# A change to a kernel

A Trainium2 kernel in raw Bass. Each change is traced through the code before it is run; then its result is given, and at the end why.

## The inputs

From the reference program:

~~~python
kernel_name = 'mk_prb_d2_jaxref_r8_00fd4c'
~~~

The reference program's inputs, by name, type and shape:

~~~text
L0_attn_query: float32 [2, 512, 256]
L0_attn_w_q: float32 [256, 2048]
L0_attn_b_q: float32 [2048]
L0_attn_w_k: float32 [256, 2048]
L0_attn_b_k: float32 [2048]
L0_attn_w_v: float32 [256, 2048]
L0_attn_b_v: float32 [2048]
L0_attn_w_o: float32 [2048, 256]
L0_attn_b_o: float32 [256]
L0_ffn_sim_matrix: float32 [256, 32]
L0_ffn_gates: float32 [32]
L0_ffn_w_q: float32 [32, 64, 256]
L0_ffn_w_k: float32 [32, 64, 256]
L0_ffn_w_v: float32 [32, 64, 256]
L0_ffn_o_weights: float32 [32, 64, 256]
L1_attn_Wq: float32 [256, 256]
L1_attn_bq: float32 [256]
L1_attn_Wk: float32 [256, 256]
L1_attn_bk: float32 [256]
L1_attn_Wv: float32 [256, 256]
L1_attn_bv: float32 [256]
L1_attn_Wo: float32 [256, 256]
L1_attn_bo: float32 [256]
L1_ffn_gate_weight: float32 [8, 256]
L1_ffn_gate_up_proj: float32 [8, 1024, 256]
L1_ffn_down_proj: float32 [8, 256, 512]
~~~

## The kernel

This version passes the check below. Parts that the changes do not touch are left out, as marked.

~~~python
from contextlib import ExitStack
import numpy as np
import concourse.bass as bass
from concourse import mybir
ALU = mybir.AluOpType
ACT = mybir.ActivationFunctionType
AX = mybir.AxisListType.X
F32 = mybir.dt.float32
F32R = mybir.dt.float32r
BF16 = mybir.dt.bfloat16
P = 128
EPS = 1e-5
# ... lines 13 to 18 left out
    return pe.matmul(out, a_lo, b_hi, start=False, stop=stop, **kw)
def build(nc, ins, out):
    x_in = ins["x"]
    T, D = x_in.shape
    B = 2
    S = T // B
    NT = T // P
    TS = S // P
    DC = D // P
    NH0 = ins["w_o0"].shape[0] * 2
    PAIRS = NH0 // 2
    E0, H0 = 32, 64
    EH = E0 * H0 // P
    NH1 = 16
    HD1 = D // NH1
    E1 = ins["w_gate_up"].shape[0]
    HALVES = ins["w_gate_up"].shape[1]
    SCALE0 = float(P) ** -0.5
    SCALE1 = float(HD1) ** -0.5
    SCORES = sum((q + 1) * P for q in range(TS))
    P_AT = [sum((j + 1) * P for j in range(q)) for q in range(TS)]
    Q_ORDER = [3, 2, 0, 1]
    T_GROUPS = [[0], [1, 3], [2]]
    T_AT, at = {}, 0
    for group in T_GROUPS:
        for kt in group:
            T_AT[kt] = at
            at += S - kt * P
    T_SPAN = [(T_AT[g[0]], sum(S - kt * P for kt in g)) for g in T_GROUPS]
    whole = ExitStack()
    def psum(name):
        return whole.enter_context(nc.psum_tensor(name, [P, 512], F32))
    banks = [psum(f"bank{n}") for n in range(8)]
    def sbuf(stack, name, shape, dt=F32):
        return stack.enter_context(nc.sbuf_tensor(name, shape, dt))
    def sem(name):
        return whole.enter_context(nc.semaphore(name))
    def wait_apart(eng, *waits):
        held = [(signal, v if isinstance(v, int) else eng.to_reg(v)) for signal, v in waits]
        eng.wait_ge(consts_done, 1)
        for signal, v in held:
            eng.wait_ge(signal, v)
    consts_done = sem("consts_done")
    xs = sbuf(whole, "x_rows", [P, NT, D])
    out_bias = sbuf(whole, "out_bias", [P, 2, D])
    xt_hi = sbuf(whole, "xnorm_T_hi", [P, DC, T], F32R)
    xt_lo = sbuf(whole, "xnorm_T_lo", [P, DC, T], F32R)
    ident = sbuf(whole, "ident", [P, P])
    ident_bf = sbuf(whole, "ident_bf", [P, P], BF16)
    mask_bf = sbuf(whole, "mask_bf", [P, P], BF16)
    ones = sbuf(whole, "ones", [P, P])
    zeros_bf = sbuf(whole, "zeros_bf", [P, 512], BF16)
    small = sbuf(whole, "biases", list(ins["biases"].shape))
    BQ0, BK0, BV0, BO0 = 0, NH0, 2 * NH0, 3 * NH0
    BQ1 = 3 * NH0 + DC
    BK1, BV1, BO1 = BQ1 + DC, BQ1 + 2 * DC, BQ1 + 3 * DC
    def layer_norm(tag):
        st = ExitStack()
        xn = sbuf(st, f"xnorm_{tag}", [P, NT, D])
        stats = sbuf(st, f"stats_{tag}", [P, NT, 6])
        mv = sbuf(st, f"mean_var_{tag}", [P, NT, 2])
        std = sbuf(st, f"std_{tag}", [P, NT, 2])
        stats_done = sem(f"stats_done_{tag}")
# ... lines 82 to 91 stand in the diff
                dve.bn_stats(stats[:, t, :], xs[:, t, :]).then_inc(stats_done, 1)
            for t in range(NT):
                dve.wait_ge(stats_done, t + 1)
                dve.bn_aggr(mv[:, t, :], stats[:, t, :]).then_inc(var_done, 1)
            dve.wait_ge(var_done, NT)
            dve.tensor_scalar(std[:, :, 0], mv[:, :, 1], EPS, None, ALU.add).then_inc(var_done, 1)
# ... lines 98 to 106 stand in the diff
                at = slice(b * S, (b + 1) * S)
                dve.tensor_tensor(xt_lo[:, c, at], banks[n][:, :], xt_hi[:, c, at].bitcast(F32),
                                  ALU.subtract).then_inc(lo_done, 1)
        def act_part(act):
            act.wait_ge(var_done, NT + 1)
            act.activation(std[:, :, 0], std[:, :, 0], ACT.Sqrt).then_inc(std_done, 1)
            for n in range(2 * DC):
                act.wait_ge(turned, n + 1)
                c, b = n // 2, n % 2
                act.activation(xt_hi[:, c, b * S:(b + 1) * S], banks[n][:, :], ACT.Copy).then_inc(hi_done, 1)
        def pe_part(pe):
            for n in range(2 * DC):
# ... lines 119 to 128 stand in the diff
            self.t_bank, self.slots = t_bank, len(pt_lo)
            self.probs = probs
            self.pt_hi = [sbuf(stack, f"probs_T_hi{k}_{tag}", [P, SCORES], F32R) for k in range(self.slots)]
            self.pt_lo = pt_lo
            self.neg_max = sbuf(stack, f"neg_max_{tag}", [P, 2, TS])
            self.row_sum = sbuf(stack, f"row_sum_{tag}", [P, 2, TS])
            self.recip = sbuf(stack, f"recip_{tag}", [P, 2, TS])
            self.scores_ready = sem(f"scores_ready_{tag}")
            self.max_ready = sem(f"max_ready_{tag}")
            self.probs_ready = sem(f"probs_ready_{tag}")
            self.recip_ready = sem(f"recip_ready_{tag}")
            self.norm_done = sem(f"norm_done_{tag}")
            self.t_ready = sem(f"t_ready_{tag}")
            self.t_high = sem(f"t_high_{tag}")
            self.t_low = sem(f"t_low_{tag}")
        def scores(self, pe, U, product):
            for n, group in enumerate(([3], [2, 0], [1])):
                if not (isinstance(U, int) and U == 0):
                    pe.wait_ge(self.probs_ready, 4 * U + (1, 3, 4)[n] - 4)
                for q in group:
                    region = SCORE_BANK[q]
                    product(pe, region, q)
                    mm = pe.matmul(region[:, q * P:(q + 1) * P], ident_bf[:, :], mask_bf[:, :],
                                   start=False, stop=True)
                mm.then_inc(self.scores_ready, 1)
        def turn(self, pe, U, u, n):
            if n == 0:
                pe.wait_ge(self.norm_done, 4 * U + 4)
            if n == 2 and self.t_bank[2] is self.t_bank[0]:
                pe.wait_ge(self.t_low, 3 * U + 1)
            at = 0
            for kt in T_GROUPS[n]:
                for q in range(kt, TS):
                    mm = pe.transpose(self.t_bank[n][:, at:at + P],
                                      self.probs[u % 2][:, P_AT[q] + kt * P:P_AT[q] + (kt + 1) * P], ident[:, :])
                    at += P
            mm.then_inc(self.t_ready, 1)
        def wait_pt(self, pe, U, kt):
            pe.wait_ge(self.t_low, 3 * U + {0: 1, 1: 2, 3: 2, 2: 3}[kt])
        def pt(self, u, kt):
            at = slice(T_AT[kt], T_AT[kt] + S - kt * P)
            return self.pt_hi[u % self.slots][:, at], self.pt_lo[u % self.slots][:, at]
        def exps(self, act, U, u):
            for n, q in enumerate(Q_ORDER):
                act.wait_ge(self.max_ready, 4 * U + (1, 3, 3, 4)[n])
                act.activation(self.probs[u % 2][:, P_AT[q]:P_AT[q] + (q + 1) * P], SCORE_BANK[q], ACT.Exp,
                               bias=self.neg_max[:, u % 2, q:q + 1], scale=1.0,
                               accum_out=self.row_sum[:, u % 2, q:q + 1]).then_inc(self.probs_ready, 1)
        def turned_high(self, act, U, u, n):
            at, w = T_SPAN[n]
            act.wait_ge(self.t_ready, 3 * U + n + 1)
            act.activation(self.pt_hi[u % self.slots][:, at:at + w], self.t_bank[n][:, 0:w], ACT.Copy)\
               .then_inc(self.t_high, 1)
        def maxima(self, dve, U, u):
            for n, q in enumerate(Q_ORDER):
                dve.wait_ge(self.scores_ready, 3 * U + (1, 2, 2, 3)[n])
                dve.tensor_reduce(self.neg_max[:, u % 2, q:q + 1], SCORE_BANK[q], AX, ALU.max, negate=True)\
                   .then_inc(self.max_ready, 1)
        def reciprocals(self, dve, U, u):
            for n in (1, 0):
                dve.wait_ge(self.probs_ready, 4 * U + (4 - 2 * n))
                dve.reciprocal(self.recip[:, u % 2, 2 * n:2 * n + 2], self.row_sum[:, u % 2, 2 * n:2 * n + 2])\
                   .then_inc(self.recip_ready, 1)
        def turned_low(self, dve, U, u, n):
            at, w = T_SPAN[n]
            dve.wait_ge(self.t_high, 3 * U + n + 1)
            dve.tensor_tensor(self.pt_lo[u % self.slots][:, at:at + w], self.t_bank[n][:, 0:w],
                              self.pt_hi[u % self.slots][:, at:at + w].bitcast(F32), ALU.subtract)\
               .then_inc(self.t_low, 1)
        def normalise(self, pool, U, u):
            for n, q in enumerate(Q_ORDER):
# ... lines 200 to 202 left out
                pool.tensor_scalar(row, row, self.recip[:, u % 2, q:q + 1], 1.0, ALU.mult, ALU.mult)\
# ... lines 204 to 251 left out
    o_low = sem("o_low")
    QK_USE = [2, 4, 10, 12]
    V_USE = [6, 14]
    OUT_USE = [8, 0]
    OUT_USE_LAST = [2, 0]
    HIGHS = 12
    QK_HIGH = [0, 2, 6, 8]
    V_HIGH = [4, 10]
    def pair_of(ap, j):
        return ap[j] if isinstance(j, int) else ap[bass.ds(j, 1)].rearrange("o p n -> (o p) n")
    def load_qk(sp, h, j):
        if not isinstance(j, int) or j:
            wait_apart(sp, (qk_split[h], 3 * j))
        sp.dma_start(qk_raw[:, h].rearrange("p c k n -> p (c k n)"), pair_of(ins["w_qk0"][h], j))\
          .then_inc(qk_loaded[h], 16)
    def load_v(sp, j):
        if not isinstance(j, int) or j:
            wait_apart(sp, (v_split, 2 * j))
        sp.dma_start(v_raw[:, :, :].rearrange("p c n -> p (c n)"), pair_of(ins["w_v0"], j))\
          .then_inc(v_loaded, 16)
    def load_o(sp, j):
        if not isinstance(j, int) or j:
            wait_apart(sp, (o_split, 2 * j))
        sp.dma_start(o_raw[:, :, :].rearrange("p h n -> p (h n)"), pair_of(ins["w_o0"], j))\
          .then_inc(o_loaded, 16)
    def split(pool, raw, parts, done, n):
        pool.tensor_scalar(parts[0], raw, 1.0, 1.0, ALU.mult, ALU.mult).then_inc(done, 1)
        pool.wait_ge(done, n + 1)
        pool.tensor_tensor(parts[1], raw, parts[0].bitcast(F32), ALU.subtract).then_inc(done, 1)
    def split_qk(pool, h, j, used):
        wait_apart(pool, (qk_loaded[h], 16 * (j + 1)), *([] if used is None else [(ring_full, used)]))
        for c in range(DC):
            mul = pool.tensor_scalar(qk_raw[:, h, c, 0, :], qk_raw[:, h, c, 0, :], SCALE0, 1.0,
                                     ALU.mult, ALU.mult)
        mul.then_inc(qk_split[h], 1)
        wait_apart(pool, (qk_split[h], 3 * j + 1))
        split(pool, qk_raw[:, h].rearrange("p c k n -> p (c k n)"),
              [w[:, h].rearrange("p c k n -> p (c k n)") for w in qk_w], qk_split[h], 3 * j + 1)
    def split_v(pool, j, used):
        wait_apart(pool, (v_loaded, 16 * (j + 1)), *([] if used is None else [(ring_full, used)]))
        split(pool, v_raw[:, :, :], [w[:, :, :] for w in v_w], v_split, 2 * j)
    def split_o(pool, j, used):
        wait_apart(pool, (o_loaded, 16 * (j + 1)), (ring_full, used))
        split(pool, o_raw[:, :, :], [w[:, :, :] for w in o_w], o_split, 2 * j)
    def bias_col(at, i, h):
        return small[:, bass.ds(2 * i + (at + h), 1)] if not isinstance(i, int) \
            else small[:, at + 2 * i + h:at + 2 * i + h + 1]
    def qk_product(pe, bank, u, k):
        h, b = u % 2, u // 2
        cols = slice(b * S, (b + 1) * S)
        for c in range(DC):
            mm = mm3(pe, bank[:, :], [w[:, h, c, k, :] for w in qk_w], (xt_hi[:, c, cols], xt_lo[:, c, cols]),
                     c == 0, c == DC - 1)
        return mm
    def qk_high(act, bank, u, k, j):
        return act.activation(qk_T[0][:, k, u, :], bank[:, :], ACT.Identity, bias=bias_col((BQ0, BK0)[k], j, u % 2))
    def qk_low(dve, bank, u, k, j):
        return dve.scalar_tensor_tensor(qk_T[1][:, k, u, :], bank[:, :], bias_col((BQ0, BK0)[k], j, u % 2),
                                        qk_T[0][:, k, u, :].bitcast(F32), ALU.add, ALU.subtract)
    loaded_x = [sem(f"loaded_x{t}") for t in range(2)]
    loaded_const = sem("loaded_const")
    loaded_sim = sem("loaded_sim")
    loaded_ident = sem("loaded_ident")
    loaded_sel = sem("loaded_sel")
# ... lines 316 to 322 stand in the diff
        sr = sbuf(st1, "seq_rep", [P, DC, B])
        sq = sbuf(st1, "squares", [P, DC, B + E0])
        sel_half = sbuf(st1, "sel_half", [E0, P])
        sel_tile = sbuf(st1, "sel_tile", [E0, EH])
        same_h = sbuf(st1, "same_h", [P, H0])
        mask = sbuf(st1, "after", [P, P])
        g = sbuf(st1, "gating", [B, 16, E0])
        gs = sbuf(st1, "gating_scalars", [B, 8])
        cmp1, cmp2 = (xn[0:B, k * TS:(k + 1) * TS, :].rearrange("b t d -> b (t d)")
                      .rearrange("b (e j) -> b e j", e=E0) for k in range(2))
        below = att.probs[0][0:B, 0:E0 * E0].rearrange("b (e j) -> b e j", e=E0)
        spread = raw[:, :, :].rearrange("p c n -> p (c n)").rearrange("p (t n) -> p t n", t=EH)
        wv_hi, wv_lo = (x[:, 0:D].rearrange("p (c m) -> p c m", c=DC) for x in (att.pt_hi[0], att.pt_lo[0]))
        wo_hi, wo_lo = (x[:, D:2 * D] for x in (att.pt_hi[0], att.pt_lo[0]))
        c_hi, c_lo = (x[:, :, :].rearrange("p h t -> p (h t)") for x in attn_T)
        r_T = sbuf(st1, "routing_T", [E0, B])
        r_spread = sbuf(st1, "routing_spread", [E0, EH, B])
        r_col = sbuf(st1, "routing_col", [P, EH, B])
        ev = sbuf(st1, "expert_v", [P, EH, D])
        eo = sbuf(st1, "expert_o", [P, EH, D])
        bias_scaled = sem("bias_scaled")
        rep_done = sem("rep_done")
        gate_step = sem("gate_step")
        sr_done = sem("sr_done")
        norms_done = sem("norms_done")
        gate_act = sem("gate_act")
        r_turned = sem("r_turned")
        r_sp_done = sem("r_sp_done")
        r_col_done = sem("r_col_done")
        spread_done = sem("spread_done")
        mixed = sem("mixed")
        mixed_hi = sem("mixed_hi")
        mixed_lo = sem("mixed_lo")
        comb = sem("comb")
        comb_hi = sem("comb_hi")
        comb_lo = sem("comb_lo")
        ffn_ready = sem("ffn_ready")
        biased = sem("biased")
        ffn_added = sem("ffn_added")
        FIRST_BANKS = [banks[n] for n in (6, 7, 0, 1, 2, 3)]
        with nc.Block() as block:
            @block.sync
            def _(sp):
                for n in range(2):
                    half = slice(n * TS, (n + 1) * TS)
                    sp.dma_start(xs[:, half, :], x_in[n * S:(n + 1) * S, :].rearrange("(t p) d -> p t d", p=P))\
                      .then_inc(loaded_x[n], 16)
                sp.dma_start(ident[:, :], ins["ident"]).then_inc(loaded_ident, 16)
                sp.dma_start(small[:, :], ins["biases"]).then_inc(loaded_const, 16)
                sp.dma_start(out_bias[:, :, :], ins["out_bias"]).then_inc(loaded_const, 16)
                for h in range(2):
                    load_qk(sp, h, 0)
                sp.dma_start(sm[:, :, :], ins["sim"].rearrange("(c p) e -> p c e", p=P)).then_inc(loaded_sim, 16)
                sp.dma_start(gates[:, :], ins["gates"]).then_inc(loaded_sim, 16)
                for tile, name in ((below, "below"), (sel_half[:, :], "sel_half"), (sel_tile[:, :], "sel_tile"),
                                   (same_h[:, :], "same_h"), (mask[:, :], "after")):
                    sp.dma_start(tile, ins[name]).then_inc(loaded_sel, 16)
                load_v(sp, 0)
                for n in range(2):
                    h = slice(n * EH // 2, (n + 1) * EH // 2)
                    sp.dma_start(ev[:, h, :], ins["expert_v"].rearrange("(t p) d -> p t d", p=P)[:, h, :])\
                      .then_inc(loaded_ev[n], 16)
                for n in range(2):
                    h = slice(n * EH // 2, (n + 1) * EH // 2)
                    sp.dma_start(eo[:, h, :], ins["expert_o"].rearrange("(t p) d -> p t d", p=P)[:, h, :])\
                      .then_inc(loaded_eo[n], 16)
                for h in range(2):
                    load_qk(sp, h, 1)
            @block.gpsimd
            def _(pool):
                pool.memset(ones[:, :], 1.0).then_inc(consts_done, 1)
# ... lines 394 to 399 stand in the diff
                pool.wait_ge(loaded_ident, 16)
                pool.tensor_scalar(ident_bf[:, :], ident[:, :], 1.0, 1.0, ALU.mult, ALU.mult)\
                    .then_inc(consts_done, 1)
                pool.wait_ge(loaded_sel, 80)
                pool.tensor_scalar(mask_bf[:, :], mask[:, :], MASKED, 1.0, ALU.mult, ALU.mult)\
# ... lines 405 to 411 stand in the diff
            def _(act):
                def high(n):
                    act.wait_ge(ring_full, n + 1)
                    qk_high(act, FIRST_BANKS[n % len(FIRST_BANKS)], n // 2, n % 2, 0).then_inc(ring_high, 1)
                ln_act(act)
                act.wait_ge(bias_scaled, 1)
                high(0)
                act.wait_ge(gate_step, 2)
                act.activation(g[:, 2, :], g[:, 1, :], ACT.Sqrt).then_inc(gate_act, 1)
                act.activation(gs[:, 1:2], gs[:, 0:1], ACT.Sqrt).then_inc(gate_act, 1)
                act.wait_ge(loaded_sim, 32)
                act.activation(g[:, 3, :], gates[:, :], ACT.Exp, scale=-1.0).then_inc(gate_act, 1)
                for n in range(1, len(FIRST_BANKS)):
                    high(n)
                act.wait_ge(gate_step, 20)
                act.activation(g[:, 14, :], g[:, 13, :], ACT.Exp, bias=gs[:, 4:5], scale=1.0,
                               accum_out=gs[:, 5:6]).then_inc(gate_act, 1)
                act.wait_ge(mixed, 1)
                act.activation(wv_hi[:, :, :], banks[4][:, 0:D].rearrange("p (c m) -> p c m", c=DC), ACT.Copy)\
                    .then_inc(mixed_hi, 1)
                act.wait_ge(mixed, 2)
                act.activation(wo_hi[:, :], banks[5][:, 0:D], ACT.Copy).then_inc(mixed_hi, 1)
                for n in range(len(FIRST_BANKS), 2 * UNITS):
                    high(n)
                for b in range(B):
                    act.wait_ge(comb, b + 1)
                    act.wait_ge(consts_done, 4)
                    act.activation(c_hi[b * H0:(b + 1) * H0, b * S:(b + 1) * S], banks[b][b * H0:(b + 1) * H0, :],
                                   ACT.Copy).then_inc(comb_hi, 1)
            @block.vector
            def _(dve):
                def low(n):
                    dve.wait_ge(ring_high, n + 1)
                    qk_low(dve, FIRST_BANKS[n % len(FIRST_BANKS)], n // 2, n % 2, 0).then_inc(ring_free, 1)
                ln_dve(dve, lambda e, t: e.wait_ge(loaded_x[t // TS], 16))
                dve.wait_ge(loaded_const, 32)
                for at, n, by in ((BQ0, NH0, SCALE0), (BQ1, DC, SCALE1)):
                    dve.tensor_scalar(small[:, at:at + n], small[:, at:at + n], by, None, ALU.mult)\
                       .then_inc(bias_scaled, 1)
                dve.wait_ge(rep_done, 1)
                dve.tensor_scalar(sr[:, :, :], banks[4][:, 0:DC * B].rearrange("p (c b) -> p c b", c=DC),
                                  1.0 / S, None, ALU.mult).then_inc(sr_done, 1)
                dve.wait_ge(sr_done, 1)
                dve.tensor_tensor(sq[:, :, 0:B], sr[:, :, :], sr[:, :, :], ALU.mult).then_inc(sr_done, 1)
                dve.wait_ge(loaded_sim, 32)
                dve.tensor_tensor(sq[:, :, B:], sm[:, :, :], sm[:, :, :], ALU.mult).then_inc(sr_done, 1)
                steps = [0]
                def link(ins_):
                    steps[0] += 1
                    ins_.then_inc(gate_step, 1)
                    dve.wait_ge(gate_step, steps[0])
                dve.wait_ge(norms_done, 1)
                nrm = banks[5]
                link(dve.tensor_copy(g[:, 1, :], nrm[0:B, E0:2 * E0]))
                link(dve.tensor_copy(gs[:, 0:1], nrm[0:B, 2 * E0:2 * E0 + 1]))
                dve.wait_ge(gate_act, 3)
                link(dve.reciprocal(g[:, 4, :], g[:, 2, :]))
                link(dve.reciprocal(gs[:, 2:3], gs[:, 1:2]))
                link(dve.tensor_scalar(g[:, 5, :], g[:, 3, :], 1.0, None, ALU.add))
                link(dve.reciprocal(g[:, 6, :], g[:, 5, :]))
                link(dve.scalar_tensor_tensor(g[:, 7, :], nrm[0:B, 0:E0], gs[:, 2:3], g[:, 4, :],
                                              ALU.mult, ALU.mult))
                link(dve.tensor_tensor(g[:, 8, :], g[:, 7, :], g[:, 6, :], ALU.subtract))
# ... lines 475 to 482 left out
                link(dve.tensor_tensor(cmp2[:, :, :], cmp2[:, :, :], below[:, :, :], ALU.mult))
# ... lines 484 to 487 left out
                link(dve.tensor_scalar(g[:, 0, :], g[:, 12, :], FLT_MAX, FLT_MAX, ALU.mult, ALU.subtract))
# ... lines 489 to 493 left out
                link(dve.scalar_tensor_tensor(g[:, 15, :], g[:, 14, :], gs[:, 6:7], g[:, 12, :],
                                              ALU.mult, ALU.mult))
# ... lines 496 to 499 left out
                dve.tensor_tensor(r_spread[:, :, :],
                                  r_T[:, :].rearrange("e (o b) -> e o b", o=1).to_broadcast([E0, EH, B]),
                                  sel_tile[:, :].rearrange("e (t o) -> e t o", o=1).to_broadcast([E0, EH, B]),
                                  ALU.mult).then_inc(r_sp_done, 1)
# ... lines 504 to 507 left out
                for n in range(2):
                    tiles, tb = slice(n * EH // 2, (n + 1) * EH // 2), EH // 2 * B
                    dve.tensor_tensor(spread[:, tiles, :].rearrange("p t (b h) -> p (t b) h", b=B),
                                      same_h[:, :].rearrange("p (o h) -> p o h", o=1).to_broadcast([P, tb, H0]),
                                      r_col[:, tiles, :].rearrange("p t (b o) -> p (t b) o", o=1)
                                      .to_broadcast([P, tb, H0]), ALU.mult).then_inc(spread_done, 1)
# ... lines 514 to 516 left out
                dve.tensor_tensor(wv_lo[:, :, :], banks[4][:, 0:D].rearrange("p (c m) -> p c m", c=DC),
                                  wv_hi[:, :, :].bitcast(F32), ALU.subtract).then_inc(mixed_lo, 1)
                dve.wait_ge(mixed_hi, 2)
                dve.tensor_tensor(wo_lo[:, :], banks[5][:, 0:D], wo_hi[:, :].bitcast(F32), ALU.subtract)\
# ... lines 521 to 523 left out
                for b in range(B):
                    dve.wait_ge(comb_hi, b + 1)
                    rows, cols = slice(b * H0, (b + 1) * H0), slice(b * S, (b + 1) * S)
                    dve.tensor_tensor(c_lo[rows, cols], banks[b][rows, :], c_hi[rows, cols].bitcast(F32),
                                      ALU.subtract).then_inc(comb_lo, 1)
                dve.wait_ge(biased, NT)
                for n in range(NT // 2):
                    dve.wait_ge(ffn_ready, n + 1)
                    rows = xs[:, 2 * n:2 * n + 2, :]
                    dve.tensor_tensor(rows, banks[4 + n][:, :].rearrange("p (t d) -> p t d", d=D), rows, ALU.add)\
                       .then_inc(ffn_added, 1)
            @block.tensor
            def _(pe):
# ... lines 537 to 544 left out
                ln_pe(pe)
                for c in range(DC):
                    for b in range(B):
                        for j in range(TS):
                            mm = pe.matmul(banks[4][:, c * B + b:c * B + b + 1],
                                           xn[:, b * TS + j, c * P:(c + 1) * P], ones[:, 0:1],
                                           start=(j == 0), stop=(j == TS - 1))
                mm.then_inc(rep_done, 1)
                pe.wait_ge(lo_done, 2 * DC)
# ... lines 554 to 600 left out
                for n in range(NT // 2):
# ... lines 602 to 606 left out
    with st2, nc.Block() as block:
        @block.sync
        def _(sp):
# ... lines 610 to 626 left out
        def _(pool):
# ... lines 628 to 646 left out
            pool.tensor_scalar(rw_hi[:, :, :], rw[:, :, :], 1.0, 1.0, ALU.mult, ALU.mult).then_inc(rw_split, 1)
            pool.tensor_scalar(al_hi[:, :], al[:, :], 1.0, 1.0, ALU.mult, ALU.mult).then_inc(al_split, 1)
            pool.wait_ge(loaded_raw1, 16)
            for c in range(DC):
                pool.tensor_scalar(raw[:, c, 0:D], raw[:, c, 0:D], SCALE1, 1.0, ALU.mult, ALU.mult)\
                    .then_inc(scaled1, 1)
            pool.wait_ge(rw_split, 1)
            pool.tensor_tensor(rw_lo[:, :, :], rw[:, :, :], rw_hi[:, :, :].bitcast(F32), ALU.subtract)\
                .then_inc(rw_split, 1)
            pool.wait_ge(scaled1, DC)
            for c in range(DC):
                pool.tensor_scalar(wqkv_hi[:, c, :], raw[:, c, :], 1.0, 1.0, ALU.mult, ALU.mult)\
                    .then_inc(split1, 1)
            pool.wait_ge(split1, DC)
            for c in range(DC):
                pool.tensor_tensor(wqkv_lo[:, c, :], raw[:, c, :], wqkv_hi[:, c, :].bitcast(F32), ALU.subtract)\
                    .then_inc(split1, 1)
            pool.wait_ge(al_split, 1)
            pool.tensor_tensor(al_lo[:, :], al[:, :], al_hi[:, :].bitcast(F32), ALU.subtract)\
# ... lines 666 to 674 left out
        def _(pe):
# ... lines 676 to 684 left out
            def project_v(b, j, r):
                pe.wait_ge(v_split, 2 * j + 2)
                for k in range(2):
                    take(r + k)
                    for n in range(2):
                        t = b * TS + 2 * k + n
                        rows = slice(t * P, (t + 1) * P)
                        for c in range(DC):
                            mm = mm3(pe, R_BANK[k][:, n * 2 * P:(n + 1) * 2 * P],
                                     (xt_hi[:, c, rows], xt_lo[:, c, rows]), [w[:, c, :] for w in v_w],
# ... lines 695 to 757 left out
        def _(act):
# ... lines 759 to 795 left out
        def _(dve):
# ... lines 797 to 799 left out
            def low_v(b, n, k):
                dve.wait_ge(ring_high, n + 1)
                dve.tensor_tensor(v_dest(v_rows[1], b, k), R_BANK[k][:, :],
                                  v_dest(v_rows[0], b, k).bitcast(F32), ALU.subtract).then_inc(ring_free, 1)
            def low_out(U, u, i):
                dve.wait_ge(o_high, U + 1)
                dve.scalar_tensor_tensor(attn_T[1][:, u % 2, :], O_BANK[:, :], bias_col(BV0, i, u % 2),
                                         attn_T[0][:, u % 2, :].bitcast(F32), ALU.add, ALU.subtract)\
                   .then_inc(o_low, 1)
            def add_out(b, r):
                for k in range(2):
                    dve.wait_ge(ring_full, r + k + 1)
                    rows = xs[:, b * TS + 2 * k:b * TS + 2 * k + 2, :]
                    dve.tensor_tensor(rows, R_BANK[k][:, :].rearrange("p (t d) -> p t d", d=D), rows, ALU.add)\
# ... lines 814 to 865 left out
    v1 = sbuf(late, "v1", [P, 2, NT, D], F32R)
    w_parts = sbuf(late, "expert_weight_parts", [P, NT, 2, E1], F32R)
    w1_raw = sbuf(late, "w1_raw", [P, DC, 2, HALF])
    w2_raw = sbuf(late, "w2_raw", [P, IC, D])
    w1 = [[sbuf(late, f"w1_0{x}", [P, DC, 2, HALF], F32R) for x in ("hi", "lo")]]
    w2 = [[sbuf(late, f"w2_0{x}", [P, IC, D], F32R) for x in ("hi", "lo")]]
    w1_loaded = sem("w1_loaded")
    w2_loaded = sem("w2_loaded")
    w1_split = sem("w1_split")
    w2_split = sem("w2_split")
    qk1 = [sbuf(late, f"qk1_{x}", [P, 2, DC, T], F32R) for x in ("hi", "lo")]
    a1_hi, a1_lo = (x[:, 0, :, :] for x in qk1)
    st4 = ExitStack()
    q4 = sbuf(st4, "q_rows", [KR, 2, T], F32R)
    k4 = sbuf(st4, "k_rows", [KR, 2, T], F32R)
    vz = sbuf(st4, "v_placed", [P, 2, 2 * NT, P], F32R)
    lg = sbuf(st4, "router_work", [P, 6, NT, E1])
    ls = sbuf(st4, "router_scalars", [P, 4, NT])
    stored_rows = sem("stored_rows")
    STORES = 2 + 4 * DC
    logits_copied = sem("logits_copied")
    rows_loaded = [sem(f"rows_loaded{h}") for h in range(2)]
    q4_ones = sem("q4_ones")
    cleared = sem("cleared")
    def span(at):
        return slice(at, at + HD1) if isinstance(at, int) else bass.ds(at, HD1)
    def load_head(sp, j, h, wait):
        rows = span((2 * j + h) * HD1)
        head = slice(2 * j + h, 2 * j + h + 1) if isinstance(j, int) else bass.ds(2 * j + h, 1)
        alibi_rows = alibi_scratch[head].rearrange("o k t -> (o k) t")
        if wait is not None:
            sp.wait_ge(*wait)
        for n in range(2):
            at = slice(2 * n * HD1, 2 * (n + 1) * HD1)
            for tile, source in ((q4, scratch[0, n:n + 1, rows, :].to_broadcast([2, HD1, T])),
                                 (k4, scratch[1, :, rows, :])):
                sp.dma_start(tile[at, h, :].bitcast(F32), source)\
                  .then_inc(rows_loaded[h], 16)
        sp.dma_start(k4[4 * HD1:KR, h, :].bitcast(F32), alibi_rows).then_inc(rows_loaded[h], 16)
    def load_half(sp, e, hf):
        at = e if isinstance(e, int) else bass.ds(e, 1)
        w1_src, w2_src = ins["w_gate_up"][at, hf], ins["w_down"][at, hf]
        if not isinstance(e, int):
            w1_src, w2_src = (w.rearrange("o p n -> (o p) n") for w in (w1_src, w2_src))
        sp.dma_start(w1_raw[:, :, :, :].rearrange("p c k n -> p (c k n)"), w1_src).then_inc(w1_loaded, 16)
        sp.dma_start(w2_raw[:, :, :].rearrange("p c n -> p (c n)"), w2_src).then_inc(w2_loaded, 16)
    def split_half_part(pool, raw_, parts, loaded, done, j, used):
        wait_apart(pool, (loaded, 16 * (j + 1)), *used)
        pool.tensor_scalar(parts[0], raw_, 1.0, 1.0, ALU.mult, ALU.mult).then_inc(done, 1)
        pool.wait_ge(done, 2 * j + 1)
        pool.tensor_tensor(parts[1], raw_, parts[0].bitcast(F32), ALU.subtract).then_inc(done, 1)
    def split_w1(pool, slot, j, *used):
        split_half_part(pool, w1_raw[:, :, :, :].rearrange("p c k n -> p (c k n)"),
                        [w[:, :, :, :].rearrange("p c k n -> p (c k n)") for w in w1[slot]], w1_loaded, w1_split, j, used)
    def split_w2(pool, slot, j, *used):
        split_half_part(pool, w2_raw[:, :, :], [w[:, :, :] for w in w2[slot]], w2_loaded, w2_split, j, used)
    with ExitStack() as st3:
        lg_T = raw[0:E1, 0, :]
        biased1 = sem("biased1")
        routed_T = sem("routed_T")
        lg_T_done = sem("lg_T_done")
        routed = sem("routed")
        ring1_full = sem("ring1_full")
        ring1_high = sem("ring1_high")
        ring1_free = sem("ring1_free")
# ... lines 931 to 937 stand in the diff
                load_half(sp, 0, 0)
                sp.dma_start(alibi_scratch[:, 0, :].rearrange("h (a t) -> h a t", a=P // NH1),
                             al_hi[:, :].bitcast(F32)).then_inc(stored_rows, 16)
                sp.dma_start(alibi_scratch[:, 1, :].rearrange("h (a t) -> h a t", a=P // NH1),
                             al_lo[:, :].bitcast(F32)).then_inc(stored_rows, 16)
                for m in range(DC):
                    for k in range(2):
                        sp.wait_ge(ring1_free, 4 * m + 2 * k + 2)
                        for which in range(2):
                            sp.dma_start(scratch[k, which, m * P:(m + 1) * P, :], qk1[which][:, k, m, :].bitcast(F32))\
                              .then_inc(stored_rows, 16)
                    if m == 0:
                        sp.wait_ge(stored_rows, 16 * (2 + 4))
                        for h in range(2):
# ... lines 952 to 962 stand in the diff
            @block.scalar
            def _(act):
                def bias1(k, m):
                    return small[:, (BQ1, BK1)[k] + m:(BQ1, BK1)[k] + m + 1]
                ln_act(act)
                for n in range(2 * 2 * DC):
                    m, k, b = n // 4, n // 2 % 2, n % 2
                    act.wait_ge(ring1_full, n + 1)
                    act.activation(qk1[0][:, k, m, b * S:(b + 1) * S], RING1[n % 6][:, :], ACT.Identity,
                                   bias=bias1(k, m)).then_inc(ring1_high, 1)
                for b in range(B):
                    act.wait_ge(routed_T, b + 1)
                    act.activation(lg_T[:, b * S:(b + 1) * S], W_BANKS[b][0:E1, :], ACT.Copy).then_inc(lg_T_done, 1)
                act.wait_ge(routed, 1)
                act.activation(lg[:, 0, :, :], ROUTE_BANK[:, 0:NT * E1].rearrange("p (t e) -> p t e", e=E1),
                               ACT.Copy).then_inc(logits_copied, 1)
                for n in range(8, QKV_USES):
                    at = 2 * (n - 8)
                    act.wait_ge(ring1_full, n + 1)
                    act.activation(v1[:, 0, at:at + 2, :], RING1[n % 6][:, :].rearrange(
                        "p (t d) -> p t d", d=D), ACT.Copy).then_inc(ring1_high, 1)
            @block.vector
            def _(dve):
                ln_dve(dve, lambda e, t: None)
                for n in range(2 * 2 * DC):
                    m, k, b = n // 4, n // 2 % 2, n % 2
                    dve.wait_ge(ring1_high, n + 1)
                    at = slice(b * S, (b + 1) * S)
                    dve.scalar_tensor_tensor(qk1[1][:, k, m, at], RING1[n % 6][:, :],
                                             small[:, (BQ1, BK1)[k] + m:(BQ1, BK1)[k] + m + 1],
                                             qk1[0][:, k, m, at].bitcast(F32), ALU.add, ALU.subtract)\
                       .then_inc(ring1_free, 1)
                for n in range(8, QKV_USES):
                    at = 2 * (n - 8)
                    dve.wait_ge(ring1_high, n + 1)
                    dve.tensor_tensor(v1[:, 1, at:at + 2, :], RING1[n % 6][:, :].rearrange(
                        "p (t d) -> p t d", d=D), v1[:, 0, at:at + 2, :].bitcast(F32), ALU.subtract)\
                       .then_inc(ring1_free, 1)
            @block.tensor
            def _(pe):
                ln_pe(pe)
                pe.wait_ge(lo_done, 2 * DC)
                for n in range(2 * 2 * DC):
                    m, k, b = n // 4, n // 2 % 2, n % 2
                    if n >= 6:
                        pe.wait_ge(ring1_free, n - 5)
                    w = slice(k * D + m * P, k * D + (m + 1) * P)
                    cols = slice(b * S, (b + 1) * S)
                    for c in range(DC):
                        mm = mm3(pe, RING1[n % 6][:, :], (wqkv_hi[:, c, w], wqkv_lo[:, c, w]),
                                 (xt_hi[:, c, cols], xt_lo[:, c, cols]), c == 0, c == DC - 1)
                    mm.then_inc(ring1_full, 1)
                for b in range(B):
                    cols = slice(b * S, (b + 1) * S)
                    for c in range(DC):
                        mm = mm3(pe, W_BANKS[b][0:E1, :], (rw_hi[:, c, :], rw_lo[:, c, :]),
                                 (xt_hi[:, c, cols], xt_lo[:, c, cols]), c == 0, c == DC - 1)
                    mm.then_inc(routed_T, 1)
                def turn_logits():
                    pe.wait_ge(lg_T_done, B)
                    for t in range(NT):
                        mm = pe.transpose(ROUTE_BANK[:, t * E1:(t + 1) * E1], lg_T[:, t * P:(t + 1) * P],
                                          ident[0:E1, 0:E1])
                    mm.then_inc(routed, 1)
                for n in range(8, QKV_USES):
# ... lines 1028 to 1030 left out
                    for t in (2 * (n - 8), 2 * (n - 8) + 1):
                        rows = slice(t * P, (t + 1) * P)
                        for c in range(DC):
                            mm = mm3(pe, RING1[n % 6][:, (t % 2) * D:(t % 2 + 1) * D],
                                     (xt_hi[:, c, rows], xt_lo[:, c, rows]),
                                     (wqkv_hi[:, c, 2 * D:3 * D], wqkv_lo[:, c, 2 * D:3 * D]), c == 0, c == DC - 1)
                    mm.then_inc(ring1_full, 1)
    with st4:
# ... lines 1039 to 1041 left out
        gt8, eq8 = (sbuf(st4, f"rank8_{x}", [P, NT, E1, E1]) for x in ("gt", "eq"))
# ... lines 1043 to 1051 left out
        def each_pair(eng, body):
            for grp in range(GROUPS):
                first = GROUP_PAIRS * grp
                body(grp, 0, first)
                with eng.Fori(1, GROUP_PAIRS - 1) as i:
# ... lines 1057 to 1060 left out
        with nc.Block() as block:
            @block.sync
            def _(sp):
# ... lines 1064 to 1069 left out
            def _(pool):
                def place(i, J, h):
# ... lines 1072 to 1075 left out
                    pool.tensor_copy(vz[:, h, :, span(was)],
                                     zeros_bf[:, 0:2 * NT * HD1].rearrange("p (k d) -> p k d", d=HD1)).then_inc(placed, 1)
# ... lines 1078 to 1088 left out
            def _(pe):
# ... lines 1090 to 1097 left out
                def weigh_v(J, u):
# ... lines 1099 to 1101 left out
                    for kt in range(TS):
                        att.wait_pt(pe, 4 * J + u, kt)
                        v = [vz[:, h, k * NT + b * TS + kt, :] for k in range(2)]
# ... lines 1105 to 1137 left out
            def _(act):
# ... lines 1139 to 1163 left out
            def _(dve):
                def low_out(grp):
                    dve.wait_ge(stored_rows, 16 * STORES)
                    for b in range(B):
                        dve.wait_ge(o1_high, B * grp + b + 1)
                        at = slice(b * S, (b + 1) * S)
                        dve.scalar_tensor_tensor(a1_lo[:, grp, at], O_BANKS[b][:, :],
                                                 small[:, BV1 + grp:BV1 + grp + 1],
                                                 a1_hi[:, grp, at].bitcast(F32), ALU.add, ALU.subtract)\
# ... lines 1173 to 1181 left out
                def per_expert(col):
                    return ls[:, col, :].rearrange("p (t o) -> p t o", o=1).to_broadcast([P, NT, E1])
                def flat(k):
                    return lg[:, k, :, :].rearrange("p t e -> p (t e)")
                four = [P, NT, E1, E1]
# ... lines 1187 to 1189 left out
                def route(stage):
                    if stage == 0:
                        link(dve.tensor_reduce(ls[:, 0, :], lg[:, 0, :, :], AX, ALU.max))
                        link(dve.tensor_tensor(lg[:, 1, :, :], lg[:, 0, :, :], per_expert(0), ALU.subtract))
                    elif stage == 1:
# ... lines 1195 to 1197 left out
                        link(dve.tensor_tensor(lg[:, 3, :, :], lg[:, 2, :, :], per_expert(2), ALU.mult))
                        link(dve.tensor_tensor(eq8[:, :, :, :], row, col, ALU.is_equal))
                    elif stage == 2:
                        link(dve.tensor_tensor(eq, eq, before8[:, :, :].rearrange("p (o e) j -> p o (e j)", o=1)
                                               .to_broadcast([P, NT, E1 * E1]), ALU.mult))
# ... lines 1203 to 1205 left out
                    else:
                        link(dve.scalar_tensor_tensor(flat(5), flat(4), 2.0, flat(3), ALU.is_lt, ALU.mult))
                        link(dve.tensor_reduce(ls[:, 3, :], lg[:, 5, :, :], AX, ALU.add))
                        link(dve.reciprocal(ls[:, 0, :], ls[:, 3, :]))
                        link(dve.tensor_tensor(lg[:, 0, :, :], lg[:, 5, :, :], per_expert(0), ALU.mult))
                        link(dve.tensor_copy(w_parts[:, :, 0, :], lg[:, 0, :, :]))
                        link(dve.tensor_tensor(w_parts[:, :, 1, :], lg[:, 0, :, :],
                                               w_parts[:, :, 0, :].bitcast(F32), ALU.subtract))
# ... lines 1214 to 1232 left out
    with late, ExitStack() as st5:
# ... lines 1234 to 1260 left out
        with nc.Block() as block:
            @block.sync
            def _(sp):
# ... lines 1264 to 1268 left out
                for n in range(4):
                    sp.wait_ge(out_added, n + 1)
                    sp.dma_start(out[2 * n * P:(2 * n + 2) * P, :].rearrange("(t p) d -> p t d", p=P),
                                 xs[:, 2 * n:2 * n + 2, :]).then_inc(stored, 16)
                sp.wait_ge(stored, 64)
            @block.gpsimd
            def _(pool):
                def half(e, hf, more, first):
                    j = 2 * e + hf
                    for k in range(2 * IC):
# ... lines 1279 to 1285 left out
                        pool.tensor_tensor(weighed[:, k % 2, :], gated[:, k % 2, :], weight, ALU.mult)\
# ... lines 1287 to 1301 left out
            def _(pe):
                for n in range(NT // 2):
                    pe.matmul(Y_BANK[n][:, :], zeros_bf[:, 0:P], zeros_bf[:, :], start=True, stop=False,
                              skip_group_check=True)
                for t in range(NT):
# ... lines 1307 to 1310 left out
                for t in range(NT):
                    rows = slice(t * P, (t + 1) * P)
                    for grp in range(GROUPS):
                        mm3(pe, Y_BANK[t // 2][:, (t % 2) * D:(t % 2 + 1) * D],
                            (a1_hi[:, grp, rows], a1_lo[:, grp, rows]),
# ... lines 1316 to 1319 left out
                    for n in range(2 * t - 2, 2 * t if t < NT - 1 else 2 * E1):
# ... lines 1321 to 1369 left out
            def _(act):
# ... lines 1371 to 1388 left out
            def _(dve):
# ... lines 1390 to 1395 left out
                def step(s, k, lag):
                    dve.wait_ge(silu_done, s + 1)
                    dve.tensor_tensor(gated[:, k % 2, :], banks[5 + 2 * (k % 2)][:, :], silu[:, k % 2, :], ALU.mult)\
# ... lines 1399 to 1401 left out
                def low(s, k):
                    dve.wait_ge(hid_high, s + 1)
                    dve.tensor_tensor(hid[1][:, k // 2, k % 2, :], weighed[:, k % 2, :],
                                      hid[0][:, k // 2, k % 2, :].bitcast(F32), ALU.subtract).then_inc(hid_low, 1)
# ... lines 1406 to 1411 left out
                for n in range(NT // 2):
                    dve.wait_ge(sums_ready, n + 1)
                    rows = xs[:, 2 * n:2 * n + 2, :]
                    dve.tensor_tensor(rows, Y_BANK[n][:, :].rearrange("p (t d) -> p t d", d=D), rows, ALU.add)\
                       .then_inc(out_added, 1)
    whole.close()
def kernel(**inputs):
# ... lines 1419 to 1423 left out
    B, S, D = x.shape
# ... lines 1425 to 1440 left out
    e1, two_i, _ = gate_up.shape
# ... lines 1442 to 1482 left out
~~~

## The check

Each version is built for the chip and then run in the instruction-level simulator with its race detector on. The run must end, and the outputs must be finite and agree with the reference within bounds. A version can fail by a data race, a semaphore race, a deadlock, NaN or inf, wrong values, a read of memory that it has not written, or a refusal by the build. The simulator fills memory that was never written with NaN and refuses most reads of bytes that still belong to an earlier tile.

## Change 1, to the kernel above

~~~diff
--- before.py
+++ after.py
@@ -82,10 +82,19 @@
         var_done = sem(f"var_done_{tag}")
         std_done = sem(f"std_done_{tag}")
         rstd_done = sem(f"rstd_done_{tag}")
-        rows_done = sem(f"rows_done_{tag}")
+        rows_done = [sem(f"rows_done{k}_{tag}") for k in range(2)]
         turned = sem(f"turned_{tag}")
         hi_done = sem(f"xt_hi_done_{tag}")
         lo_done = sem(f"xt_lo_done_{tag}")
+        def rows(eng, k):
+            for t in range(k, NT, 2):
+                eng.tensor_scalar(xn[:, t, :], xs[:, t, :], mv[:, t, 0:1], std[:, t, 1:2],
+                                  ALU.subtract, ALU.mult).then_inc(rows_done[k], 1)
+        def pool_part(pool):
+            pool.wait_ge(rstd_done, 1)
+            rows(pool, 1)
+        def wait_rows(eng, t):
+            eng.wait_ge(rows_done[t % 2], t // 2 + 1)
         def dve_part(dve, x_ready):
             for t in range(NT):
                 x_ready(dve, t)
@@ -98,9 +107,7 @@
             dve.wait_ge(std_done, 1)
             dve.reciprocal(std[:, :, 1], std[:, :, 0]).then_inc(rstd_done, 1)
             dve.wait_ge(rstd_done, 1)
-            for t in range(NT):
-                dve.tensor_scalar(xn[:, t, :], xs[:, t, :], mv[:, t, 0:1], std[:, t, 1:2],
-                                  ALU.subtract, ALU.mult).then_inc(rows_done, 1)
+            rows(dve, 0)
             for n in range(2 * DC):
                 dve.wait_ge(hi_done, n + 1)
                 c, b = n // 2, n % 2
@@ -119,10 +126,10 @@
                 c, b = n // 2, n % 2
                 for j in range(TS):
                     t = b * TS + j
-                    pe.wait_ge(rows_done, t + 1)
+                    wait_rows(pe, t)
                     mm = pe.transpose(banks[n][:, j * P:(j + 1) * P], xn[:, t, c * P:(c + 1) * P], ident[:, :])
                 mm.then_inc(turned, 1)
-        return st, xn, rows_done, hi_done, lo_done, dve_part, act_part, pe_part
+        return st, xn, wait_rows, hi_done, lo_done, dve_part, act_part, pe_part, pool_part
     SCORE_BANK = {3: banks[0][:, 0:S], 2: banks[1][:, P:P + 3 * P], 0: banks[1][:, 0:P], 1: banks[2][:, 0:2 * P]}
     class Attention:
         def __init__(self, tag, stack, t_bank, probs, pt_lo):
@@ -316,7 +323,7 @@
     loaded_ev = [sem(f"loaded_ev{t}") for t in range(2)]
     loaded_eo = [sem(f"loaded_eo{t}") for t in range(2)]
     ln0 = layer_norm("0")
-    st1, xn, rows_done, hi_done, lo_done, ln_dve, ln_act, ln_pe = ln0
+    st1, xn, wait_rows, hi_done, lo_done, ln_dve, ln_act, ln_pe, ln_pool = ln0
     with st1:
         sm = sbuf(st1, "sim", [P, DC, E0])
         gates = sbuf(st1, "gates", [B, E0])
@@ -394,6 +401,7 @@
                 pool.memset(zeros_bf[:, :], 0.0).then_inc(consts_done, 1)
                 pool.memset(c_hi[:, :].bitcast(F32), 0.0).then_inc(consts_done, 1)
                 pool.memset(c_lo[:, :].bitcast(F32), 0.0).then_inc(consts_done, 1)
+                ln_pool(pool)
                 for h in range(2):
                     split_qk(pool, h, 0, None)
                 split_v(pool, 0, None)
@@ -405,7 +413,7 @@
                     .then_inc(consts_done, 1)
                 pool.wait_ge(loaded_const, 32)
                 for t in range(NT):
-                    pool.wait_ge(rows_done, t + 1)
+                    wait_rows(pool, t)
                     pool.tensor_tensor(xs[:, t, :], xs[:, t, :], out_bias[:, 0, :], ALU.add).then_inc(biased, 1)
                 split_qk(pool, 0, 1, 6)
             @block.scalar
@@ -931,7 +939,7 @@
         ROUTE_BANK, W_BANKS = banks[4], banks[3:5]
         RING1 = [banks[n] for n in (5, 6, 7, 0, 1, 2)]
         QKV_USES = 12
-        stn, xn, rows_done, hi_done, lo_done, ln_dve, ln_act, ln_pe = layer_norm("1")
+        stn, xn, wait_rows, hi_done, lo_done, ln_dve, ln_act, ln_pe, ln_pool = layer_norm("1")
         with stn, nc.Block() as block:
             @block.sync
             def _(sp):
@@ -952,11 +960,13 @@
                             load_head(sp, 0, h, None)
             @block.gpsimd
             def _(pool):
+                ln_pool(pool)
+                wait_rows(pool, NT - 1)
                 pool.memset(q4[4 * HD1:KR, :, :].bitcast(F32), 1.0).then_inc(q4_ones, 1)
                 pool.wait_ge(q4_ones, 1)
                 pool.memset(vz[:, :, :, :].bitcast(F32), 0.0).then_inc(cleared, 1)
                 for t in range(NT):
-                    pool.wait_ge(rows_done, t + 1)
+                    wait_rows(pool, t)
                     pool.tensor_tensor(xs[:, t, :], xs[:, t, :], out_bias[:, 1, :], ALU.add).then_inc(biased1, 1)
                 split_w1(pool, 0, 0)
                 split_w2(pool, 0, 0)
~~~

### Trace

1. The hunks, in order.
- Hunk 1: `rows_done` becomes two semaphores per norm. New helpers are `rows(eng, k)`, `pool_part` and `wait_rows`. They touch `xn`, `xs`, `mv`, `std`, `rstd_done`.
- Hunk 2: the DVE loop over all t becomes `rows(dve, 0)`.
- Hunk 3: the PE wait becomes `wait_rows(pe, t)`. The return tuple gains `pool_part`.
- Hunk 4: unpacking for norm "0".
- Hunk 5: `ln_pool(pool)` goes after four memsets and before `split_qk`.
- Hunk 6: the bias add into `xs` waits through `wait_rows(pool, t)`.
- Hunk 7: unpacking for norm "1".
- Hunk 8: `ln_pool(pool)` and `wait_rows(pool, NT - 1)` go ahead of the `q4` memset, and the bias add uses `wait_rows`.

2. Sizes. `Q_ORDER` has four entries and `banks[n][:, :]` (512 columns) pairs with `slice(b * S, (b + 1) * S)`, so S = 512, TS = 4, NT = 8. `banks[4 + n][:, :].rearrange("p (t d) -> p t d", d=D)` against two rows of `xs` gives D = 256, DC = 2.

3. Semaphore counts. DVE writes t = 0, 2, 4, 6 and takes `rows_done[0]` to 1, 2, 3, 4. Pool writes t = 1, 3, 5, 7 and takes `rows_done[1]` to 1, 2, 3, 4. `wait_rows` asks:
- t = 0: `rows_done[0]` ≥ 1.
- t = 1: `rows_done[1]` ≥ 1.
- t = 4: `rows_done[0]` ≥ 3.
- t = 7: `rows_done[1]` ≥ 4.

Each threshold equals the position of row t in its engine's list. Can different increments meet one wait? Each semaphore has one incrementing engine. The Trainium skill (PSUM — Partial Sum Buffer) gives the VectorE and GpSimdE queues as strict FIFO, with engine-attached increments firing on completion. Value v then names the v-th row and no other.

4. Pool's inputs. The operands `xn`, `xs`, `mv`, `std` all come from `sbuf(...)`, so no PSUM operand reaches GpSimd. Who writes each before Pool's first read?
- `std[:, t, 1:2]`: `dve.reciprocal(std[:, :, 1], std[:, :, 0]).then_inc(rstd_done, 1)`, met by `pool.wait_ge(rstd_done, 1)`.
- `mv[:, t, 0:1]`: `bn_aggr` takes `var_done` to 8, and `dve.wait_ge(var_done, NT)` precedes the EPS add (`var_done` 9). ACT waits for 9 and raises `std_done`, DVE waits on that and raises `rstd_done`. All eight `mv` writes lie before it.
- `xs`, norm 0: DVE waits `loaded_x[t // TS]` ≥ 16 before each `bn_stats`, and `stats_done` is waited for up to 8 before the last `bn_aggr`. Both loads are complete upstream of `rstd_done`.
- `xs`, norm 1: the last printed writer is DVE's `add_out` in an earlier block, ahead of the same stats chain.

`rstd_done` now has two waiters at 1 and still a single increment, so both see the same event.

5. Legality of the new instruction. The Pool instruction is a `tensor_scalar` with two fp32 pointer scalars and the ops subtract and mult. Both scalars share a dtype, have shape [128, 1], and start at partition 0 on 4-byte boundaries. The Trainium skill does not say which op pairs or how many pointer scalars GpSimd's `tensor_scalar` accepts. Every printed Pool `tensor_scalar` uses mult, mult with at most one pointer, which hints at a narrower set but proves nothing. No printed line shows a refusal, and the point stays open. The arithmetic, (x − mean) · rstd in fp32, is unchanged.

6. Readers of `xn`. PE, n = 0 (c = 0, b = 0), waits t = 0..3: `[0]`≥1, `[1]`≥1, `[0]`≥2, `[1]`≥2. For n = 1 it waits t = 4..7: `[0]`≥3, `[1]`≥3, `[0]`≥4, `[1]`≥4. Each transpose follows the wait for its own row. The `banks[4]` row-sum matmuls read all of `xn` after `ln_pe(pe)`, when all eight waits have passed. DVE and Pool write different t slices, so their bytes are disjoint.

7. The alias `cmp1, cmp2 = xn[0:B, k * TS:(k + 1) * TS, :]`. DVE overwrites these in the gating steps, over rows that Pool now writes. Is Pool's write ordered before? DVE passes `dve.wait_ge(rep_done, 1)` first. That increment sits on the last row-sum matmul, behind PE's wait for `rows_done[1]` ≥ 4. The chain Pool → PE → DVE covers both the write and PE's reads. The first writes to `cmp1` are in left-out lines 475 to 482, which follow that wait.

8. The bias add `xs[:, t, :] += out_bias` overwrites what the norm read. For even t, `rows_done[0]` ≥ t/2 + 1 orders it after DVE's read. For odd t the reader is Pool itself, and the explicit wait on `rows_done[1]` orders it by semaphore. The Trainium skill (GPSIMD Engine Reference) warns that consecutive Pool instructions are no barrier between cores, and this wait supplies the order. Does DVE's `bn_stats` read of an odd row stay ordered? It lies upstream of `rstd_done`, which Pool has waited for. The removed loop carried no waits of its own, and `dve.wait_ge(rstd_done, 1)` stays.

9. Deadlock in block 1. Pool now stalls at `rstd_done` after the memsets. What does `rstd_done` need? DVE needs `loaded_x`, `stats_done`, `var_done` and `std_done`. ACT's first instruction needs `var_done` ≥ 9. SP issues the x loads first, with no wait. None of these involve Pool. PE's lines 537 to 544, ahead of `ln_pe`, are left out. The `consts_done` values 1 to 4 come from memsets before the stall. Values 5 and 6 (`ident_bf`, `mask_bf`) come after the stall, but need only `rstd_done`, DMA loads and Pool's own split waits, none of which need PE. `split_qk(pool, h, 0, None)` and `split_v(pool, 0, None)` drop the `ring_full` wait, so Pool runs on to the bias add. The order of `consts_done` increments is as before. No cycle forms.

10. Neighbours in block 1. `ln_pool` follows memsets of `ones`, `zeros_bf`, `c_hi`, `c_lo` and precedes scaling of `qk_raw`. None of them is a tensor that the row instruction touches.

11. Block for norm 1. Pool waits `rstd_done`, writes four rows, and waits `rows_done[1]` ≥ 4, which its own instructions supply. `ln_dve` there has a no-op `x_ready`, and `ln_act` is ACT's first work, so `rstd_done` arrives without Pool. The `q4` and `vz` memsets start later. `q4`, `vz` and `xn` are separate live allocations, and `load_head` writes `q4[0:4*HD1]`, apart from the memset's `4 * HD1:KR`. The waits on `q4_ones` are in left-out lines, and the counts of `q4_ones` and `cleared` are unchanged.

12. Resources and names. No SBUF or PSUM is added. There are two more semaphores in total. The Trainium skill (Trainium Architecture — The Big Picture) gives 256 per core, and the full count cannot be formed from the printed lines. The returned `rows_done` is renamed `wait_rows`. A use of the old name in left-out lines would break the build, but none is printed. The helper `rows` is local to `layer_norm`, where no printed line rebinds it.

13. Weighing. No printed line shows a race, a miscount or a cycle. The open points are the builder's acceptance of a two-pointer subtract/mult on GpSimd and the semaphore total, both of them build refusals and neither shown. The riskiest new access is Pool's read of `mv` and `std`, closed by `pool.wait_ge(rstd_done, 1)`. Next is the odd-row overwrite of `xs`, closed by `wait_rows(pool, t)`. The version is expected to pass.

Verdict before the run: it passes the check (chance of passing: 85 in 100).

### Result

The version passed the check.

## Why change 1 passed

A near version failed with a data race:

~~~text
RaceCondition: Serialization hazard (Pool instruction with Q7 core 4 writing SBUF partitions 64-79 then Pool instruction with Q7 core 0 writing SBUF partitions 64-79): the earlier instruction is Pool instruction #262 and engine Pool is only synchronized with Pool instructions through #258 when the current instruction issues; two Q7 cores both reading, or both writing, the same 16 SBUF partitions at the same time can corrupt data and hang the Pool engine (seen on trn2 hardware). Make the Pool engine wait for the earlier instruction's completion before it issues the current one.
Earlier instruction:
[cut]
~~~

From that version to this one:

~~~diff
--- before.py
+++ after.py
@@ -962,4 +962,5 @@
             def _(pool):
                 ln_pool(pool)
+                wait_rows(pool, NT - 1)
                 pool.memset(q4[4 * HD1:KR, :, :].bitcast(F32), 1.0).then_inc(q4_ones, 1)
                 pool.wait_ge(q4_ones, 1)
~~~

The weak place is Pool's queue in the norm "1" block. `ln_pool(pool)` issues four `tensor_scalar` writes to `xn[:, t, :]` for t = 1, 3, 5, 7, each over all 128 partitions. The next Pool instruction is `pool.memset(q4[4 * HD1:KR, :, :].bitcast(F32), 1.0)`. With D = 256 and NH1 = 16, HD1 = 16, so the memset starts at partition 64.

The near version lacks `wait_rows(pool, NT - 1)`. Its message names Q7 core 4 and then core 0 writing partitions 64-79, with #262 as the earlier instruction and Pool synchronized only through #258. Likely #262 is the t = 7 row write, four instructions on, and the later instruction is the memset, served by core 0.

The deciding rule comes from the message: two Q7 cores must not both write the same 16 partitions at once, even in different tensors. The Trainium skill (GPSIMD Engine Reference) says consecutive Pool instructions are no barrier between cores.

The added line waits for `rows_done[1]` ≥ 4, the last row write's completion. Before the change the memset stood first in Pool's part. The chip is not run.

The trace in hindsight. The trace forecast the pass without finding the closest risk. Step 11 noted the wait on `rows_done[1]` ≥ 4 but cleared the `q4` memset as "separate live allocations", missing the shared partitions 64-79; step 13 ranked other accesses riskiest. Step 10 used the same tensor-only test.

Step 11 is false in one detail: it puts the waits on `q4_ones` in left-out lines, but `pool.wait_ge(q4_ones, 1)` is printed right after the memset.

Steps 3, 4, 8 and 9 (counts, `rstd_done`, the `xs` overwrite, no cycle) carried the forecast. The pass settles step 5's doubt on the two-pointer subtract/mult for the build and simulator, step 12's semaphore total and old name. Steps 4 (last `xs` writer), 7, 9 and 11 rested partly on left-out lines.

To carry over. When work is added to the Pool queue, compare the partition range of each neighbouring Pool instruction, not only the tensor names. Where one covers all partitions and the next starts at another partition, look for a wait on the earlier one's completion semaphore.
